# A change to a kernel

A Trainium2 kernel in raw Bass. Each change is traced through the code before it is run; then its result is given, and at the end why.

## The inputs

From the reference program:

~~~python
kernel_name = 'mk_prb_d2_jaxref_r8_d1cbe7'
~~~

The reference program's inputs, by name, type and shape:

~~~text
L0_attn_tokens: float32 [8, 512, 128]
L0_attn_wq: float32 [8, 128, 64]
L0_attn_wk: float32 [8, 128, 64]
L0_attn_wv: float32 [8, 128, 64]
L0_attn_wo: float32 [8, 64, 128]
L0_attn_w_lr: float32 [128, 2]
L0_attn_w_target: float32 [128, 128]
L0_attn_w_gates: float32 [128, 8]
L0_attn_rms_w: float32 [128]
L0_ffn_gate_w: float32 [16, 128]
L0_ffn_gate_bias: float32 [16]
L0_ffn_w1: float32 [16, 64, 128]
L0_ffn_w2: float32 [16, 128, 64]
L0_ffn_w3: float32 [16, 64, 128]
L0_ffn_ws1: float32 [64, 128]
L0_ffn_ws2: float32 [128, 64]
L0_ffn_ws3: float32 [64, 128]
L1_attn_Wq: float32 [128, 128]
L1_attn_Wk: float32 [128, 128]
L1_attn_Wv: float32 [128, 128]
L1_attn_Wo: float32 [128, 128]
L1_ffn_Wqkv: float32 [6, 128, 3072]
L1_ffn_q_scale: float32 [6, 64]
L1_ffn_k_scale: float32 [6, 64]
L1_ffn_Wo: float32 [6, 1024, 128]
L1_ffn_ln_g: float32 [6, 128]
L1_ffn_ln_b: float32 [6, 128]
L1_ffn_W1: float32 [6, 128, 682]
L1_ffn_b1: float32 [6, 682]
L1_ffn_W2: float32 [6, 341, 128]
L1_ffn_b2: float32 [6, 128]
~~~

## The kernel

This version passes the check below. Parts that the changes do not touch are left out, as marked.

~~~python
from contextlib import ExitStack
import numpy as np
import concourse.bass as bass
from concourse import mybir
F32 = mybir.dt.float32
BF16 = mybir.dt.bfloat16
ALU = mybir.AluOpType
ACT = mybir.ActivationFunctionType
AX = mybir.AxisListType
P = 128
D = 128
B, N = 8, 512
T = N // P
NEG = -1.0e30
BANKS, BANK = 8, 512
H0, E0 = 8, 64
PAIRS0 = H0 * E0 // P
EXPERTS, INTER, GROUPS, TOPK, TOPG = 16, 64, 4, 4, 2
CH0 = EXPERTS * INTER // P
H1, E1 = 16, 8
HG = 4
DEPTH, HL, EL, WIN = 6, 16, 64, 32
INNER = HL * EL
PAIRSL = INNER // P
DI = int(D * 4 * 2 / 3)
CW = [114, 114, 113]
QK_SCALE = 8.0
LN_EXP = "natural_log_exp_and_others"
TINY = 2.0 ** 24
LN_TINY_HALF = 12.0 * float(np.log(2.0))
class Steps:
    def __init__(self, sem, keys, past=()):
        self.sem, self.keys, self.past = sem, list(keys), set(past)
        self.at = {k: n + 1 for n, k in enumerate(self.keys)}
        self.n = len(self.keys)
        assert len(self.at) == self.n
        self.sent = 0
    def prime(self, eng, but=0):
        if self.n > but:
            eng.sem_inc(self.sem, self.n - but)
        self.sent = self.n - but
    def value(self, it, key):
        return (it + 1) * self.n + self.at[key]
    def before(self, it, key):
        return it * self.n + self.at[key]
    def wait(self, eng, it, key):
        if key not in self.past:
            eng.wait_ge(self.sem, self.value(it, key))
    def wait_before(self, eng, it, key):
        if key not in self.past:
            eng.wait_ge(self.sem, self.before(it, key))
    def done(self, ins, key):
        assert self.keys[self.sent % self.n] == key, (key, self.keys[self.sent % self.n])
        self.sent += 1
        ins.then_inc(self.sem, 1)
def settle(eng, passed):
    eng.sem_inc(passed, 1)
class Ring:
    def __init__(self, filled, slots, banks=BANKS):
        self.steps = Steps(filled, [key for key, _ in slots])
        self.banks = banks
        self.index = {key: n for n, (key, _) in enumerate(slots)}
        self.readers = [r for _, r in slots]
    def bank(self, key):
        return self.index[key] % self.banks
    def take(self, pe, it, key):
        n = self.index[key]
        if n >= self.banks:
            for steps, k in self.readers[n - self.banks]:
                steps.wait(pe, it, k)
        else:
            last = max(m for m in range(len(self.readers)) if m % self.banks == n % self.banks)
            for steps, k in self.readers[last]:
                steps.wait_before(pe, it, k)
        return self.bank(key)
    def freed(self, key):
        n = self.index[key]
        if n >= self.banks:
            return [(steps, steps.n + steps.at[k]) for steps, k in self.readers[n - self.banks] if k not in steps.past]
        last = max(m for m in range(len(self.readers)) if m % self.banks == n % self.banks)
        return [(steps, steps.at[k]) for steps, k in self.readers[last] if k not in steps.past]
    def take_both(self, pe, it, keys, also=()):
        latest = {}
        for steps, at in [*also, *(one for key in keys for one in self.freed(key))]:
            latest[steps] = max(at, latest.get(steps, at))
        for steps, at in latest.items():
            pe.wait_ge(steps.sem, it * steps.n + at)
        return [self.bank(key) for key in keys]
    def full(self, eng, it, key):
        self.steps.wait(eng, it, key)
        return self.bank(key)
class Chain:
    def __init__(self, eng, sem, n, once=False):
        self.eng, self.sem, self.n, self.sent, self.once = eng, sem, n, 0, once
    def link(self, it, ins):
        ins.then_inc(self.sem, 1)
        self.sent += 1
        self.eng.wait_ge(self.sem, self.sent if self.once else it * self.n + self.sent)
    def end(self):
        assert self.sent == self.n, self.sent
        self.sent = 0
PARITIES = 2
WK = 2 * WIN
MOVES = [6, 8, 8, 8]
def turn(t):
    return [("t", t, j) for j in range(4)]
def score(t):
    return [("sa", t)] + [("s", t, p) for p in range(PARITIES)]
def turn_probs(t):
    return [("pt", t, k) for k in range(2)]
def output(t):
    return [("oa", t)] + [("o", t, p) for p in range(PARITIES)]
def hidden_chunks():
    return [(a, c) for c in range(3) for a in ("gate", "up")]
def step(name):
    kind, *at = name.split(".")
    return (kind, *(int(n) for n in at))
BODY = [step(name) for name in """
# ... lines 119 to 127 left out
OF_LAST = (turn(3) + turn_probs(2) + score(3) + [("w", 3)] + output(2) + turn_probs(3) + output(3)
           + [("y",), ("xt",), ("xn",)] + hidden_chunks() + [("y2",)])
TRIPS = DEPTH * B
class Shared:
    def __init__(self, nc, ctx):
        def sb(name, shape, dt=F32):
            return ctx.enter_context(nc.sbuf_tensor(name, shape, dt))
        self.ident = sb("ident", [P, P])
        self.identb = sb("identb", [P, P], BF16)
        self.maskc = sb("maskc", [P, P], BF16)
        self.maskw = sb("maskw", [P, 2, WK], BF16)
        self.eps5 = sb("eps5", [P, 1])
        self.epst = sb("epst", [P, 1])
        self.lnt = sb("lnt", [P, 1])
        self.passed = ctx.enter_context(nc.semaphore("passed"))
        self.state = sb("state", [P, B + 1, N + 1])
        self.psum = [ctx.enter_context(nc.psum_tensor(f"psum{b}", [P, BANK], F32)) for b in range(BANKS)]
def routing():
    return [("rt", k) for k in range(ROUTE)]
def expert_chunks(chunks):
    return [step for c in chunks for step in
            ([("h1", c), ("g", c - 1), ("h3", c)] if c else [("h1", c), ("h3", c)])]
def projections():
    return [(a, p) for p in range(PAIRS0) for a in "qk"] + [("v", t) for t in range(T)]
def wide_heads(extra):
    out = []
    for n in range(UNITS0 + PV_LAG0):
        if n - TURN_LAG0 in range(UNITS0):
            out.append(("at", n - TURN_LAG0))
        if n < UNITS0:
            out.append(("as", n))
        if n >= PV_LAG0:
            m = n - PV_LAG0
            out.append(("ap", m))
            if m % T == T - 1:
                out.append(("oc", m // T))
        out += extra.get(n, [])
    return out
def narrow_heads():
    out = []
    for r in range(RANKS):
        first, second, third = [[("bs", r + 1, i)] if r + 1 < RANKS else [] for i in reversed(range(1, T))]
        out += [("bn", 0)] + first if r == 0 else first + rest_of(r - 1)
        out += [("bt", r, 0)] + second + [("bt", r, 1), ("bp", r, 0)] + third + [("bp", r, 1), ("bt", r, 2)]
        out += [("bo", r - 1)] if r else []
        out += [("bn", r + 1)] if r + 1 < RANKS else []
    return out
def rest_of(r):
    return [("bp", r, 2), ("bp", r, 3), ("oe", r)]
def scores_of(r):
    return [[("bs", r, i)] for i in reversed(range(1, T))]
def flat(parts):
    return [step for part in parts for step in part]
ROUTE = 13
UNITS0 = PAIRS0 * T
TURN_LAG0, PV_LAG0 = 2, 3
PROBS0, PROBTS0 = 3, 2
RANKS = 4
ACC = BANKS - 1
QUAD = 4
EARLY = 7
SPLIT = {2 * n + 2: [("rt", EARLY + n)] for n in range(ROUTE - EARLY)}
CLOSE = {UNITS0 + 1: [("h1", 0)]}
EXPERT = ([("gs",), ("h3", 0), ("h1", 1), ("ag",), ("h3", 1), ("cq", 0), ("g", 0), ("ab",), ("h1", 2), ("g", 1),
           ("h3", 2), ("cq", 1)] + expert_chunks(range(3, CH0 + 1))
          + [("ya",), ("nx", 0), ("nx", 1), ("nx", 2), ("xt",), ("tt",), ("y",)])
FIRST = [("nx", 0), ("nx", 1), ("nx", 2), ("xt",), ("tt",)]
HEAD = [("gr",)] + projections() + [("rt", n) for n in range(EARLY)] + wide_heads({**SPLIT, **CLOSE}) + EXPERT
LAST_RANK = RANKS - 1
LAST = ([("ln",), ("x1t",), ("q1",), ("k1",), ("v1",)] + flat(scores_of(0)) + narrow_heads() + rest_of(LAST_RANK)
        + [("bo", LAST_RANK), ("ot",), ("y1",)])
PROJECTED = projections()
LOOP = (PROJECTED[:2] + [("ln",)] + PROJECTED[2:4] + [("gr",)] + PROJECTED[4:5] + [("x1t",), ("rt", 0), ("rt", 1)] + PROJECTED[5:6]
        + [("rt", 2), ("rt", 3), ("rt", 4), ("q1",), ("k1",), ("v1",)] + PROJECTED[6:7] + [("bs", 0, 3)] + PROJECTED[8:9]
        + [("bs", 0, 2)] + PROJECTED[9:10] + [("bs", 0, 1)] + PROJECTED[7:8] + PROJECTED[10:] + narrow_heads()
        + wide_heads({**SPLIT, **CLOSE, 0: rest_of(LAST_RANK) + [("rt", 5)], 1: [("bo", LAST_RANK), ("rt", 6)], 3: [("ot",)],
                      5: [("y1",)]}) + EXPERT)
class Buffers0:
    def __init__(self, nc, ctx):
        def sb(name, shape, dt=F32):
            return ctx.enter_context(nc.sbuf_tensor(name, shape, dt))
        GR = H0 + EXPERTS
        self.maskc_f, self.maskw_f = sb("maskc_f", [P, P]), sb("maskw_f", [P, 2, WK])
        self.wq, self.wk, self.wv = (sb(n, [P, H0 * E0]) for n in ("wq", "wk", "wv"))
        self.wo = sb("wo", [P, PAIRS0, D])
        self.wgr = sb("wgr", [P, GR])
        self.rmsw, self.gbias = sb("rmsw", [P, 1]), sb("gbias", [P, EXPERTS])
        self.w1, self.w3 = sb("w1", [P, (EXPERTS + 1) * INTER]), sb("w3", [P, (EXPERTS + 1) * INTER])
        self.w2 = sb("w2", [P, CH0 + 1, D])
        self.sel, self.sel0 = sb("sel", [P, CH0 // QUAD, P]), sb("sel0", [P, P])
        self.tie16, self.tie4 = sb("tie16", [P, EXPERTS, EXPERTS]), sb("tie4", [P, GROUPS, GROUPS])
        self.hmq, self.hmk, self.kone = sb("hmq", [P, RANKS]), sb("hmk", [P, RANKS]), sb("kone", [P, RANKS])
        self.wq1, self.wk1 = sb("wq1", [P, D]), sb("wk1", [P, D])
        self.wv1, self.wo1 = sb("wv1", [P, D]), sb("wo1", [P, D])
        self.xin, self.xr, self.xn, self.tn = (sb(n, [P, T, D]) for n in ("xin", "xr", "xn", "tn"))
        self.stats, self.mv = sb("stats", [P, T, 6]), sb("mv", [P, T, 2])
        self.stats1, self.mv1 = sb("stats1", [P, T, 6]), sb("mv1", [P, T, 2])
        self.lnv, self.rstd, self.ms, self.lnm, self.rrms, self.lnv1, self.rstd1 = (
            sb(n, [P, T]) for n in ("lnv", "rstd", "ms", "lnm", "rrms", "lnv1", "rstd1"))
        self.xnT, self.tT = sb("xnT", [P, N]), sb("tT", [P, N])
        self.egr, self.sig = sb("egr", [P, T, GR]), sb("sig", [P, T, GR])
        self.biased, self.gmax = sb("biased", [P, T, EXPERTS]), sb("gmax", [P, T, GROUPS])
        self.gt4, self.eq4 = sb("gt4", [P, T, GROUPS, GROUPS]), sb("eq4", [P, T, GROUPS, GROUPS])
        self.rank4, self.keep, self.pen = (sb(n, [P, T, GROUPS]) for n in ("rank4", "keep", "pen"))
        self.kept = sb("kept", [P, T, EXPERTS])
        self.rank16 = sb("rank16", [P, T, EXPERTS])
        self.qT, self.kT = sb("qT", [P, PAIRS0, N]), sb("kT", [P, PAIRS0, N])
        self.v = sb("v", [P, T, H0 * E0])
        self.negmax = sb("negmax", [P, UNITS0, 2])
        self.prob, self.probT = sb("prob", [P, PROBS0, 2, N]), sb("probT", [P, PROBTS0, 2, N])
        self.sums, self.rsum = sb("psums", [P, T, H0]), sb("rsum", [P, T, H0])
        self.gain, self.gT = sb("gain", [P, T, PAIRS0, 32]), sb("gT", [P, N])
        self.oT = sb("oT", [P, PAIRS0, N])
        self.act1, self.hT = sb("act1", [P, 2, N]), sb("hT", [P, CH0 + 1, N])
        self.x1, self.x1n, self.x1T = sb("x1", [P, T, D]), sb("x1n", [P, T, D]), sb("x1T", [P, N])
        self.qz1, self.kz1 = sb("qz1", [P, RANKS, N]), sb("kz1", [P, RANKS, N])
        self.v1a = sb("v1a", [P, T, H1, 32])
        self.nm = sb("nm", [P, 2, T, P])
        self.pb = sb("pb", [P, 2, RANKS, N])
        self.oz, self.rec1, self.on = sb("oz", [P, 2, N]), sb("rec1", [P, RANKS, T, RANKS]), sb("on", [P, T, D])
        self.oT1, self.sumout = sb("oT1", [P, N]), sb("sumout", [P, T, D])
        self.const_loaded, self.const_made = (ctx.enter_context(nc.semaphore(n)) for n in ("const_loaded", "const_made"))
def pass0(nc, io, sh, ctx):
    buf = Buffers0(nc, ctx)
    for order, trips, first, name in ((FIRST, 1, 0, "n"), (HEAD, 1, 0, "h"), (LOOP, B - 1, 1, "m"), (LAST, 1, B, "l")):
        with ExitStack() as inner:
            mixed_layer(nc, io, sh, buf, inner, order, trips, first, name)
def mixed_layer(nc, io, sh, buf, ctx, order, trips, first, name):
# ... lines 256 to 267 left out
    qz1, kz1, v1a, nm, pb, oz, rec1, on = buf.qz1, buf.kz1, buf.v1a, buf.nm, buf.pb, buf.oz, buf.rec1, buf.on
# ... lines 269 to 271 left out
    GR = H0 + EXPERTS
    has = set(order)
    def sem(what):
        return ctx.enter_context(nc.semaphore(what + "_" + name))
    EVERY = set(FIRST) | set(LOOP)
    def steps(what, step_of):
        found = lambda keys: [x for x in map(step_of, keys) if x is not None]
        keys = found(order)
        return Steps(sem(what) if keys else None, keys, set(found(EVERY)) - set(keys))
    def named(**kinds):
        return lambda key: kinds.get(key[0])
    def placed(*kinds):
        return lambda key: key if key[0] in kinds else None
    def each(kind, n):
        keys = [(key[1:], x) for key in order if key[0] == kind for x in range(n)]
        past = {(key[1:], x) for key in EVERY if key[0] == kind for x in range(n)} - set(keys)
        return keys, past
    def counted(what, kind, n):
        keys, past = each(kind, n)
        return Steps(sem(what) if keys else None, keys, past)
# ... lines 292 to 302 left out
    augmented = steps("augmented", placed("bn"))
    normed_b = steps("normed_b", placed("bo"))
    multiplied = steps("multiplied", lambda key: key[1] if key[0] == "h3" and key[1] < CH0 else None)
    gated = steps("gated", lambda key: key[1] if key[0] == "g" or key == ("h3", CH0) else None)
# ... lines 307 to 318 left out
    link, rlink, passed = sem("link"), sem("rlink"), sh.passed
    def slots_of(key):
        kind, at = key[0], key[1:]
# ... lines 322 to 333 left out
        if kind in freed:
# ... lines 335 to 337 left out
        if kind in ("xt", "gr", "q", "k", "v", "x1t", "v1", "ot", "ag"):
# ... lines 339 to 345 left out
    ring = Ring(sem("filled"), slots, BANKS - 1) if slots else None
# ... lines 347 to 350 left out
    def chunk(c):
        return P if c < CH0 else INTER
    def unit(n):
        p, i = divmod(n, T)
        return p, i, (i + 1) * P
# ... lines 356 to 358 left out
    ALL_LOADED = 16 * (len(loads) + 7)
    ALL_MADE = 11
    opening = order is FIRST
    tokens = "s (t p) d -> p (s t) d"
    def each_trip(eng, body):
        if trips == 1:
            body(0, first)
        else:
            for it in range(trips):
                body(it, it + first)
    with nc.Block() as block:
        @block.sync
        def _(sp):
            if opening:
# ... lines 373 to 379 left out
                sp.dma_start(tie4[:, :, :], io["tie4"].partition_broadcast(P)).then_inc(const_loaded, 16)
                sp.dma_start(w2[:, 0:CH0, :], io["w2"]).then_inc(const_loaded, 16)
                sp.dma_start(w2[0:INTER, CH0, :], io["ws2"]).then_inc(const_loaded, 16)
                return
            if ("y1",) in has:
                sp.sem_inc(stored, 16)
            def body(it, s):
                if ("y",) in has:
# ... lines 388 to 394 left out
                    sp.dma_start(xr[:, :, :], io["x"][own].rearrange(tokens, p=P)).then_inc(xr_loaded, 16)
                if ("y1",) in has:
                    moved.wait(sp, it, "sum")
                    settle(sp, passed)
                    done = slice(s - 1, s)
                    sp.dma_start(io["sums"][done].rearrange(tokens, p=P), sumout[:, :, :]).then_inc(stored, 16)
            each_trip(sp, body)
            if ("y1",) in has:
                sp.wait_ge(stored, 16 * trips + 16)
        @block.gpsimd
        def _(pool):
            if not opening:
                return
            for dst, value in ((eps5[:, :], 1e-5), (epst[:, :], float(np.finfo(np.float32).eps)),
                               (sh.lnt[:, :], LN_TINY_HALF), (v1a[:, :, :, :], 0.0), (nm[:, :, :, :], 0.0),
                               (gain[:, :, :, :], 0.0), (state[:, :, :], 0.0)):
                nc.gpsimd.memset(dst, value).then_inc(const_made, 1)
            pool.wait_ge(const_made, 7)
            nc.gpsimd.memset(v1a[:, :, :, E1:E1 + 1], 1.0).then_inc(const_made, 1)
# ... lines 414 to 416 left out
            nc.gpsimd.tensor_copy(sh.maskw[:, :, :], buf.maskw_f[:, :, :]).then_inc(const_made, 1)
        @block.tensor
        def _(pe):
            if opening:
                pe.wait_ge(const_loaded, ALL_LOADED)
                pe.wait_ge(const_made, ALL_MADE)
            ring.steps.prime(pe)
            outs.prime(pe)
            def take(it, *keys, also=()):
                return [psum[b] for b in ring.take_both(pe, it, keys, also)]
            def turn4(it, key, src):
                ps, = take(it, key)
                for t in range(T):
                    last = nc.tensor.transpose(ps[:, t * P:(t + 1) * P], src(t), ident[:, :])
                ring.steps.done(last, key)
            def product(it, key, lhsT, rhs, m=P):
                ps, = take(it, key)
                ring.steps.done(nc.tensor.matmul(ps[0:m, :], lhsT, rhs, start=True, stop=True), key)
            def output(ps, tiles):
                for t in tiles:
                    yt = ps[:, t * D:(t + 1) * D]
                    for p in range(PAIRS0):
                        nc.tensor.matmul(yt, oT[:, p, t * P:(t + 1) * P], wo[:, p, :], start=(p == 0), stop=False)
                    for c in range(CH0 + 1):
                        m = chunk(c)
                        last = nc.tensor.matmul(yt, hT[0:m, c, t * P:(t + 1) * P], w2[0:m, c, :],
                                                start=False, stop=(c == CH0))
                return last
            def free_acc(it, out):
                if out in before_out:
                    evicted.wait(pe, it, before_out[out])
                else:
                    evicted.wait_before(pe, it, ("oc", PAIRS0 - 1))
            def fill(it, key):
                kind, at = key[0], key[1:]
                if kind == "xt":
                    pe.wait_ge(normed.sem, normed.value(it, "xn"))
                    settle(pe, passed)
                    turn4(it, key, lambda t: xn[:, t, :])
                elif kind == "tt":
                    pe.wait_ge(normed.sem, normed.value(it, "tn"))
                    settle(pe, passed)
                    turn4(it, key, lambda t: tn[:, t, :])
# ... lines 460 to 465 left out
                elif kind in ("q", "k"):
                    w = wq if kind == "q" else wk
                    if key == PROJECTED[0]:
                        pe.wait_ge(moved.sem, moved.before(it, "tT"))
                        settle(pe, passed)
                    product(it, key, w[:, at[0] * P:(at[0] + 1) * P], tT[:, :])
                elif kind == "v":
                    product(it, key, tT[:, at[0] * P:(at[0] + 1) * P], wv[:, :])
                elif kind == "as":
                    p, i, nk = unit(at[0])
                    if i == 0:
                        pe.wait_ge(copied.sem, copied.value(it, ("k", p)))
                        settle(pe, passed)
                    banks = take(it, (*key, 0), (*key, 1))
# ... lines 480 to 486 left out
                elif kind == "at":
                    p, i, nk = unit(at[0])
                    for e in range(2):
                        pe.wait_ge(exped.sem, exped.value(it, (at, e)))
                        settle(pe, passed)
                        ps, = take(it, (*key, e))
# ... lines 493 to 495 left out
                        ring.steps.done(last, (*key, e))
                elif kind == "ap":
                    p, i, nk = unit(at[0])
                    if i == 0:
                        free_acc(it, ("oc", p))
                        settle(pe, passed)
                    if at[0] == 0:
                        pe.wait_ge(copied.sem, copied.value(it, ("v", T - 1)))
                        settle(pe, passed)
                    pe.wait_ge(turned_v.sem, turned_v.value(it, ("at", at[0])))
                    pe.wait_ge(turned_s.sem, turned_s.value(it, ("at", at[0])))
                    settle(pe, passed)
                    for j in range(i + 1):
                        for e in range(2):
                            h = 2 * p + e
                            last = nc.tensor.matmul(acc[64 * e:64 * e + 64, i * P:(i + 1) * P],
                                                    v[:, j, h * E0:(h + 1) * E0],
                                                    probT[:, at[0] % PROBTS0, e, j * P:(j + 1) * P],
                                                    start=(i == 0 and j == 0), stop=(j == i), skip_group_check=True)
                    if i == T - 1:
                        outs.done(last, ("oc", p))
                elif kind == "ag":
                    pe.wait_ge(routed.sem, routed.value(it, "comb"))
                    pe.wait_ge(moved.sem, moved.value(it, "gain"))
                    settle(pe, passed)
                    turn4(it, key, lambda t: gain[:, t, :, :].rearrange("p b h -> p (b h)"))
                elif kind == "ab":
                    pe.wait_ge(copied.sem, copied.value(it, ("ag",)))
                    settle(pe, passed)
                    banks = take(it, *((*key, p) for p in range(PAIRS0)))
                    for p in range(PAIRS0):
                        rows = slice(32 * p, 32 * p + 32)
                        ring.steps.done(nc.tensor.matmul(banks[p][:, :], sel0[rows, :], gT[rows, :], start=True, stop=True),
                                        (*key, p))
                elif kind in ("h1", "h3"):
                    c, m = at[0], chunk(at[0])
                    product(it, key, (w1 if kind == "h1" else w3)[:, c * P:c * P + m], xnT[:, :], m)
                elif kind == "cq":
                    if at[0] == 0:
                        pe.wait_ge(copied.sem, copied.value(it, ("ag",)))
                        settle(pe, passed)
                    banks = take(it, *((*key, b) for b in range(QUAD)))
                    for b in range(QUAD):
                        rows = slice(32 * b, 32 * b + 32)
                        ring.steps.done(nc.tensor.matmul(banks[b][:, :], sel[rows, at[0], :], gT[rows, :], start=True, stop=True),
                                        (*key, b))
                elif kind == "ya":
                    pe.wait_ge(gained.sem, gained.value(it, ((), PAIRS0 - 1)))
                    pe.wait_ge(gated.sem, gated.value(it, CH0))
                    settle(pe, passed)
                    ps, = take(it, key)
                    ring.steps.done(output(ps, range(2)), key)
                elif kind == "y":
                    outs.done(output(psum[ring.bank(("ya",))], range(2, T)), key)
                elif kind == "x1t":
                    pe.wait_ge(normed.sem, normed.value(it, "x1n"))
                    settle(pe, passed)
                    turn4(it, key, lambda t: x1n[:, t, :])
                elif kind == "q1":
                    pe.wait_ge(copied.sem, copied.value(it, ("x1t",)))
                    settle(pe, passed)
                    product(it, key, wq1[:, :], x1T[:, :])
                elif kind == "k1":
                    product(it, key, wk1[:, :], x1T[:, :])
                elif kind == "v1":
                    ps, = take(it, key)
                    for t in range(T):
                        last = nc.tensor.matmul(ps[:, t * D:(t + 1) * D], x1T[:, t * P:(t + 1) * P], wv1[:, :],
                                                start=True, stop=True)
                    ring.steps.done(last, key)
                elif kind == "bs":
                    r, i = at
                    nk = (i + 1) * P
                    if i == T - 1:
                        pe.wait_ge(qspread.sem, qspread.value(it, ((), r)))
                        pe.wait_ge(kspread.sem, kspread.value(it, ((), r)))
                        settle(pe, passed)
                    banks = take(it, *((*key, g) for g in range(RANKS)))
                    for g in range(RANKS):
                        rows = slice(32 * g, 32 * g + 32)
                        nc.tensor.matmul(banks[g][:, 0:nk], qz1[rows, r, i * P:(i + 1) * P], kz1[rows, r, 0:nk],
                                         start=True, stop=False, skip_group_check=True)
                    if i == 1:
                        for g in range(RANKS):
                            rows = slice(32 * g, 32 * g + 32)
                            nc.tensor.matmul(banks[g][:, 2 * P:3 * P], qz1[rows, r, 0:P], kz1[rows, r, 0:P],
                                             start=False, stop=False, skip_group_check=True)
                    tiles = 2 if i == 1 else 1
                    for g in range(RANKS):
                        own = banks[g][:, i * P:(i + tiles) * P].rearrange("p (t n) -> p t n", t=tiles)
                        ring.steps.done(nc.tensor.matmul(own, identb[:, :], maskc[:, :].unsqueeze(1).to_broadcast([P, tiles, P]),
                                                         start=False, stop=True, skip_group_check=True), (*key, g))
                elif kind == "bn":
                    r = at[0]
                    pe.wait_ge(maxed_b.sem, maxed_b.value(it, ((r, 1), RANKS - 1)))
                    settle(pe, passed)
                    turn4(it, key, lambda t: nm[:, r % 2, t, :])
                elif kind == "bt":
                    r, j = at
                    if j == 0:
                        pe.wait_ge(augmented.sem, augmented.value(it, ("bn", r)))
                        settle(pe, passed)
                    banks = take(it, *((*key, g) for g in range(RANKS)))
                    for g in range(RANKS):
                        rows = slice(32 * g, 32 * g + 32)
                        nc.tensor.matmul(banks[g][:, 0:N - j * P], kz1[rows, r, j * P:(j + 1) * P], qz1[rows, r, j * P:N],
                                         start=True, stop=False, skip_group_check=True)
                    if j == 2:
# ... lines 604 to 612 left out
                elif kind == "bp":
# ... lines 614 to 617 left out
                    if at == (0, 0):
                        pe.wait_ge(copied.sem, copied.value(it, ("v1",)))
                        settle(pe, passed)
                    pe.wait_ge(exped_b.sem, exped_b.value(it, ((r, min(j, 2)), RANKS - 1)))
                    settle(pe, passed)
                    for g in range(RANKS):
# ... lines 624 to 633 left out
                elif kind == "ot":
                    pe.wait_ge(normed_b.sem, normed_b.value(it, ("bo", RANKS - 1)))
                    settle(pe, passed)
                    turn4(it, key, lambda t: on[:, t, :])
                elif kind == "y1":
                    pe.wait_ge(copied.sem, copied.value(it, ("ot",)))
                    settle(pe, passed)
                    ps, = take(it, key)
# ... lines 642 to 645 left out
            def body(it, s):
                for key in order:
                    fill(it, key)
            each_trip(pe, body)
        @block.scalar
        def _(act):
# ... lines 652 to 658 left out
            def full(it, key):
                return psum[ring.full(act, it, key)]
            def rsqrt(it, key, out, tmp, src, scale, eps):
                chain.link(it, nc.scalar.activation(tmp, src, ACT.Ln, bias=eps[:, 0:1], scale=scale))
                rooted.done(nc.scalar.activation(out, tmp, ACT.Exp, scale=-0.5), key)
            def read(it, key):
# ... lines 665 to 709 left out
                elif kind == "h1":
                    c, m = at[0], chunk(at[0])
                    if c >= 2:
                        gated.wait(act, it, c - 2)
                        settle(act, passed)
                    silued.done(nc.scalar.activation(act1[0:m, c % 2, :], full(it, key)[0:m, :], ACT.Silu), c)
# ... lines 716 to 737 left out
            def body(it, s):
                for key in order:
                    read(it, key)
                chain.end()
            each_trip(act, body)
        @block.vector
        def _(dve):
# ... lines 745 to 751 left out
            V = nc.vector
# ... lines 753 to 755 left out
            def full(it, key):
                return psum[ring.full(dve, it, key)]
            def moments(it, src, stats, mv, key):
                for t in range(T):
                    last = V.bn_stats(stats[:, t, :], src[:, t, :])
                chain.link(it, last)
                settle(dve, passed)
                for t in range(T):
                    last = V.bn_aggr(mv[:, t, :], stats[:, t, :])
                measured.done(last, key)
            def normalize(it, dst, src, mv, scale, key, root, norm):
                measured.wait(dve, it, key)
                rooted.wait(dve, it, root)
                for t in range(T):
                    last = V.tensor_scalar(dst[:, t, :], src[:, t, :], mv[:, t, 0:1], scale[:, t:t + 1],
                                           ALU.subtract, ALU.mult)
                normed.done(last, norm)
            def rank(it, values, gt, eq, tie, out, n):
                other = values.unsqueeze(2).to_broadcast([P, T, n, n])
                own = values.unsqueeze(3).to_broadcast([P, T, n, n])
                V.tensor_tensor(gt, other, own, ALU.is_gt)
                yield
                chain.link(it, V.tensor_tensor(eq, other, own, ALU.is_equal))
                yield
                chain.link(it, V.tensor_tensor(eq, eq, tie[:, :, :].unsqueeze(1).to_broadcast([P, T, n, n]), ALU.mult))
                yield
                chain.link(it, V.tensor_tensor(gt, gt, eq, ALU.add))
                yield
                chain.link(it, V.tensor_reduce(out[:, :, :], gt, AX.X, ALU.add))
# ... lines 785 to 807 left out
            def work(it, s, key):
# ... lines 809 to 848 left out
                elif kind == "gs":
                    exped.wait(dve, it, ((UNITS0 - 1,), 1))
                    settle(dve, passed)
                    chain.link(it, V.reciprocal(rsum[:, :, :], sums[:, :, :]))
                    wide = [P, T, PAIRS0, H0]
                    moved.done(V.tensor_tensor(gain[:, :, :, 0:H0], rsum[:, :, :].unsqueeze(2).to_broadcast(wide),
                                               sig[:, :, 0:H0].unsqueeze(2).to_broadcast(wide), ALU.mult), "gain")
                elif kind == "ab":
                    for p in range(PAIRS0):
                        evicted.wait(dve, it, ("oc", p))
                        settle(dve, passed)
                        gained.done(V.tensor_tensor(oT[:, p, :], full(it, (*key, p))[:, :], oT[:, p, :], ALU.mult), (at, p))
                elif key == ("h3", CH0):
                    m = chunk(CH0)
                    silued.wait(dve, it, CH0)
                    settle(dve, passed)
                    gated.done(V.tensor_tensor(hT[0:m, CH0, :], full(it, key)[0:m, :], act1[0:m, CH0 % 2, :], ALU.mult), CH0)
                elif kind == "h3":
                    c = at[0]
                    silued.wait(dve, it, c)
                    settle(dve, passed)
                    multiplied.done(V.tensor_tensor(act1[:, c % 2, :], full(it, key)[:, :], act1[:, c % 2, :], ALU.mult), c)
                elif kind == "g":
# ... lines 872 to 874 left out
                    settle(dve, passed)
                    gated.done(V.tensor_tensor(hT[:, c, :], hT[:, c, :], act1[:, c % 2, :], ALU.mult), c)
                elif kind == "y":
                    dve.wait_ge(xr_loaded, (it + 1) * 16)
                    outs.wait(dve, it, key)
                    settle(dve, passed)
                    moved.done(V.tensor_tensor(x1[:, :, :], psum[ring.bank(("ya",))][:, :].rearrange("p (t d) -> p t d", t=T),
                                               xr[:, :, :], ALU.add), "x1")
                elif kind == "ln":
                    moved.wait_before(dve, it, "x1")
                    settle(dve, passed)
                    moments(it, x1, buf.stats1, buf.mv1, "var1")
                    normalize(it, x1n, x1, buf.mv1, rstd1, "var1", "rstd1", "x1n")
                elif kind == "k1":
                    ps = full(it, key)
                    for r in range(RANKS):
                        kspread.done(V.tensor_scalar(kz1[:, r, :], ps[:, :], hmk[:, r:r + 1], kone[:, r:r + 1], ALU.mult, ALU.add),
                                     (at, r))
                elif kind == "bs":
                    r, i = at
                    for g in range(RANKS):
                        col = 32 * g + E1 * ((r + 1) % RANKS)
                        scores = full(it, (*key, g))
                        last = V.tensor_reduce(nm[:, r % 2, i, col:col + 1], scores[:, 0:(i + 1) * P], AX.X, ALU.max, negate=True)
                        if i == 1:
                            last = V.tensor_reduce(nm[:, r % 2, 0, col:col + 1], scores[:, 2 * P:3 * P], AX.X, ALU.max,
                                                   negate=True)
                        maxed_b.done(last, (at, g))
                elif kind == "bn":
                    r = at[0]
                    augmented.done(V.tensor_tensor(qz1[:, r, :], full(it, key)[:, :], qz1[:, r, :], ALU.add), key)
                    if r == 0:
                        copied.wait(dve, it, ("x1t",))
                        settle(dve, passed)
                        own = slice(s - 1, s)
                        V.tensor_copy(state[0:D // 2, own, 0:N].rearrange("p s n -> p (s n)"), x1T[0:D // 2, :])
                        V.tensor_copy(state[D // 2:D, own, 1:N + 1].rearrange("p s n -> p (s n)"), x1T[D // 2:D, :])
                elif kind == "bo":
                    r = at[0]
                    src = full(it, key)[:, :].rearrange("p (t g c) -> p t g c", t=T, g=RANKS)
                    chain.link(it, V.reciprocal(rec1[:, r, :, :], src[:, :, :, E1]))
                    heads = on[:, :, :].rearrange("p t (g r e) -> p t g r e", g=RANKS, r=RANKS)
                    normed_b.done(V.tensor_tensor(heads[:, :, :, r, :], src[:, :, :, 0:E1],
                                                  rec1[:, r, :, :].unsqueeze(3).to_broadcast([P, T, RANKS, E1]), ALU.mult), key)
                elif kind == "y1":
                    ps = full(it, key)
                    settle(dve, passed)
                    dve.wait_ge(stored, it * 16 + 16)
                    settle(dve, passed)
                    moved.done(V.tensor_tensor(sumout[:, :, :], ps[:, :].rearrange("p (t d) -> p t d", t=T), x1[:, :, :],
                                               ALU.add), "sum")
            def body(it, s):
                for key in order:
                    work(it, s, key)
                chain.end()
            each_trip(dve, body)
def pass1(nc, io, sh, ctx):
    buf = Buffers(nc, ctx)
    transformer(nc, io, sh, buf, ctx, BODY)
    transformer(nc, io, sh, buf, ctx, OF_LAST)
class Buffers:
    def __init__(self, nc, ctx):
        def sb(name, shape, dt=F32):
            return ctx.enter_context(nc.sbuf_tensor(name, shape, dt))
        self.wqkv, self.wol = sb("wqkv", [P, 3 * INNER]), sb("wol", [P, PAIRSL, D])
        self.w1l, self.w2l = sb("w1l", [P, 2 * DI]), sb("w2l", [P, 3, D])
        self.b1l = sb("b1l", [P, 2, 3])
        self.lng, self.lnb, self.b2l = sb("lng", [P, 1]), sb("lnb", [P, 1]), sb("b2l", [P, 1])
        self.qks = sb("qks", [P, 2, DEPTH, EL])
        self.rot = sb("rot", [P, 4, T, EL])
        self.rots = sb("rots", [P, 4, T, EL])
        self.xw = sb("xw", [P, N + 1])
        self.xm = sb("xm", [P, N + 1])
        self.least = sb("least", [P, 1])
        self.sq = sb("sq", [P, 2, BANK])
        self.ss, self.ssc = sb("ss", [P, 2, 2 * HL]), sb("ssc", [P, 2, 2 * HL])
        self.lns, self.rn = sb("lns", [P, 2 * HL]), sb("rn", [P, 2, 2 * HL])
        self.cs = sb("cs", [P, 2, 4, 2, BANK])
        self.qk = sb("qk", [P, 4, BANK])
        self.qTl = sb("qTl", [P, 2, PAIRSL, P])
        self.kTl = sb("kTl", [P, PAIRSL, WIN + N])
        self.vl = sb("vl", [P, T, PARITIES, BANK])
        self.vw = sb("vw", [P, 2, 3, BANK])
        self.negmaxl = sb("negmaxl", [P, 2, PAIRSL, PARITIES])
        self.probl = sb("probl", [P, 2, PAIRSL, PARITIES, WK])
        self.pT = sb("pT", [P, PAIRSL, P])
        self.suml, self.rs = sb("suml", [P, 2, PAIRSL, PARITIES]), sb("rs", [P, 2, PAIRSL, PARITIES])
        self.oTl = sb("oTl", [P, PAIRSL, N])
        self.stats, self.mv = sb("statsl", [P, T, 6]), sb("mvl", [P, T, 2])
        self.lnv, self.rstd = sb("lnvl", [P, T]), sb("rstdl", [P, T])
        self.x2, self.x2T = sb("x2", [P, T, D]), sb("x2T", [P, N])
        self.gel, self.hf = sb("gel", [P, 2, N]), sb("hf", [P, 3, N])
        self.qkv_loaded = [ctx.enter_context(nc.semaphore(f"qkv_loaded{j}")) for j in range(6)]
        self.o_loaded, self.ffn_loaded, self.rot_loaded, self.made = (
            ctx.enter_context(nc.semaphore(n)) for n in ("o_loaded", "ffn_loaded", "rot_loaded", "made"))
        self.vmoved = [ctx.enter_context(nc.semaphore(f"vmoved{t}")) for t in range(T)]
def transformer(nc, io, sh, buf, ctx, order):
# ... lines 972 to 980 left out
    def sem(name):
        return ctx.enter_context(nc.semaphore(name + ("_tail" if last_part else "")))
    def steps(name, step_of):
        found = lambda keys: [x for x in map(step_of, keys) if x is not None]
        keys = found(order)
        return Steps(sem(name), keys, set(found(BODY)) - set(keys))
    def place(*kinds, only=lambda where: True):
        return lambda key: key[1:] if key[0] in kinds and only(key[1:]) else None
    def last_of(kind, step):
        return lambda key: step if key[0] == kind else None
# ... lines 991 to 1016 left out
    link, rlink, passed = sem("linkl"), sem("rlinkl"), sh.passed
    def readers(key):
        kind, at = key[0], key[1:]
# ... lines 1020 to 1042 left out
    ring = Ring(sem("filledl"), [(key, readers(key)) for key in order if key[0] not in ("n", "w", "sa", "oa")])
    def wait_made(steps, eng, it, key, before):
        (steps.wait_before if before else steps.wait)(eng, it, key)
    rest_at = lambda l, s: bass.ds((s + B - 1) % B + 1 - (l * B + s + TRIPS - 1) // TRIPS, 1)
    rest_loads = lambda l, s: (l * B + s + B - 1) // B + 1
    def values(t, w, p):
        if (w, p) in ((1, 0), (3, 1)):
            return vl[64 * p:64 * p + 64, t, p, :]
        return vw[64 * p:64 * p + 64, t % 2, {0: 0, 2: 1}.get(w, 2), :]
    with nc.Block() as block:
        @block.sync
        def _(sp):
            def load_output(layer):
                sp.dma_start(wol[:, :, :], io["wol"][layer].rearrange("l (c p) d -> p (l c) d", p=P)).then_inc(o_loaded, 16)
            def load_ffn(layer):
                sp.dma_start(w1l[:, :], io["w1l"][layer].rearrange("l p n -> p (l n)")).then_inc(ffn_loaded, 16)
                for dst, name in ((lng, "lng"), (lnb, "lnb"), (b2l, "b2l")):
                    sp.dma_start(dst[:, :], io[name][layer].rearrange("l p -> p l")).then_inc(ffn_loaded, 16)
                at = 0
                for c, m in enumerate(CW):
                    sp.dma_start(w2l[0:m, c, :], io["w2l"][layer][:, at:at + m, :].rearrange("l p d -> p (l d)")
                                 ).then_inc(ffn_loaded, 16)
                    for a in range(2):
                        sp.dma_start(b1l[0:m, a, c:c + 1], io["b1l"][layer][:, a * DI + at:a * DI + at + m]
                                     .rearrange("l p -> p l")).then_inc(ffn_loaded, 16)
                    at += m
            def load_qkv(layer, j):
                cols = slice(j * BANK, (j + 1) * BANK)
                sp.dma_start(wqkv[:, cols], io["wqkv"][layer][:, :, cols].rearrange("l p n -> p (l n)")
                             ).then_inc(qkv_loaded[j], 16)
# ... lines 1073 to 1122 left out
        FFN_LOADS = 4 + 3 * 3
# ... lines 1124 to 1177 left out
            def score_half(t, banks, pairs):
                last = [None, None]
                for c in pairs:
                    for w in range(4):
                        for p in range(PARITIES):
                            rows = slice(64 * p, 64 * p + 64)
                            last[p] = nc.tensor.matmul(
                                banks[p][WIN * w:WIN * w + WIN, c * WK:(c + 1) * WK],
                                qTl[rows, t % 2, c, WIN * w:WIN * w + WIN],
                                kTl[rows, c, t * P + WIN * w:t * P + WIN * w + WK],
                                start=False, stop=True, skip_group_check=True)
                return last
# ... lines 1190 to 1368 left out
        def _(dve):
# ... lines 1370 to 1372 left out
            V = nc.vector
            chain = Chain(dve, link, LINKS1)
            HALF = D // 2
            def unshift(ins_of, it_rows=((0, HALF, 0), (HALF, D, 1))):
                for a, b, d in it_rows:
                    last = ins_of(a, b, d)
                return last
            def sum_squares(it, piece):
                squared.wait(dve, it, piece)
                j = piece[1]
                summed.done(V.tensor_reduce(ss[:, piece[0] % 2, 8 * j:8 * j + 8], sq[:, j % 2, :].rearrange("p (h c) -> p h c", c=EL),
                                            AX.X, ALU.add), piece)
            def scale_tables(l):
                for a in range(2):
                    for b in (2 * a, 2 * a + 1):
                        V.tensor_tensor(rots[:, b, :, :], rot[:, b, :, :], qks[:, a, bass.ds(l, 1), :].to_broadcast([P, T, EL]),
                                        ALU.mult).then_inc(scaled, 1)
            def center(it, t, p):
                maxed.wait(dve, it, (t, p))
                centered.done(V.tensor_tensor(
                    probl[:, t % 2, :, p, :], psum[ring.bank(("s", t, p))][:, :].rearrange("p (c k) -> p c k", k=WK),
                    negmaxl[:, t % 2, :, p].unsqueeze(2).to_broadcast([P, PAIRSL, WK]), ALU.add), (t, p))
            def total(it, t, p):
                exped.wait(dve, it, (t, p))
                totalled.done(V.tensor_reduce(suml[:, t % 2, :, p], probl[:, t % 2, :, p, :], AX.X, ALU.add), (t, p))
# ... lines 1398 to 1477 left out
def pass2(nc, io, sh, ctx):
    ident, state, psum = sh.ident, sh.state, sh.psum
    def sb(name, shape, dt=F32):
        return ctx.enter_context(nc.sbuf_tensor(name, shape, dt))
    def sem(name):
        return ctx.enter_context(nc.semaphore(name))
    xf, sums, out = sb("xf", [P, N]), sb("sums_in", [P, T, D]), sb("outs", [P, T, D])
    straight, turned, added, loaded, stored = (sem(n) for n in ("straight", "turned", "added", "loaded", "stored2"))
    passed = sh.passed
    tokens = "s (t p) d -> p (s t) d"
    with nc.Block() as block:
        @block.sync
        def _(sp):
            sp.sem_inc(stored, 16)
            with sp.Fori(0, B) as s:
                sp.wait_ge(added, s + 1)
                settle(sp, passed)
                sp.dma_start(sums[:, :, :], io["sums"][bass.ds(s, 1)].rearrange(tokens, p=P)).then_inc(loaded, 16)
                sp.wait_ge(added, s + 2)
                settle(sp, passed)
                sp.dma_start(io["out"][bass.ds(s, 1)].rearrange(tokens, p=P), out[:, :, :]).then_inc(stored, 16)
            sp.wait_ge(stored, 16 * B + 16)
        @block.scalar
        def _(act):
            with act.Fori(0, B) as s:
                act.wait_ge(turned, s + 1)
                one = bass.ds(s, 1)
                nc.scalar.copy(xf[0:D // 2, :], state[0:D // 2, one, 0:N].rearrange("p s n -> p (s n)"))
                nc.scalar.copy(xf[D // 2:D, :], state[D // 2:D, one, 1:N + 1].rearrange("p s n -> p (s n)")
                               ).then_inc(straight, 1)
        @block.tensor
        def _(pe):
            pe.sem_inc(turned, 1)
            with pe.Fori(0, B) as s:
                pe.wait_ge(straight, s + 1)
                pe.wait_ge(added, s + 1)
                for t in range(T):
                    last = nc.tensor.transpose(psum[0][:, t * P:(t + 1) * P], xf[:, t * P:(t + 1) * P], ident[:, :])
                last.then_inc(turned, 1)
        @block.vector
        def _(dve):
            dve.sem_inc(added, 1)
            with dve.Fori(0, B) as s:
                dve.wait_ge(turned, s + 2)
                dve.wait_ge(loaded, s * 16 + 16)
                dve.wait_ge(stored, s * 16 + 16)
                nc.vector.tensor_tensor(out[:, :, :], psum[0][:, :].rearrange("p (t d) -> p t d", t=T), sums[:, :, :],
                                        ALU.add).then_inc(added, 1)
LINKS0 = {"n": 1, "h": 18, "m": 23, "l": 5}
LINKS1 = 1
def build(nc, io):
    with ExitStack() as ctx:
        sh = Shared(nc, ctx)
        with ExitStack() as inner:
            pass0(nc, io, sh, inner)
        with ExitStack() as inner:
            pass1(nc, io, sh, inner)
        with ExitStack() as inner:
            pass2(nc, io, sh, inner)
# ... lines 1537 to 1552 left out
def masks():
    q, k = np.arange(P)[:, None], np.arange(P)[None, :]
    causal = np.where(k <= q, 0.0, NEG)
    r, own = np.arange(WK)[None, :], q % WIN
    later = np.where((own <= r) & (r <= own + WIN), 0.0, NEG)
    first = np.where((q < WIN) & (r < WIN), NEG, later)
    return causal.astype(np.float32), np.stack([first, later], 1).astype(np.float32)
def kernel(**inputs):
# ... lines 1561 to 1599 left out
    io = {k[3:]: nc.dram_tensor(k, v.shape, mybir.dt.from_np(v.dtype), kind="ExternalInput").ap()
          for k, v in arrays.items()}
    io["out"] = nc.dram_tensor("out", (B, N, D), F32, kind="ExternalOutput").ap()
    io["sums"] = nc.dram_tensor("sums", (B, N, D), F32, kind="Internal").ap()
# ... lines 1604 to 1607 left out
~~~

## The check

Each version is built for the chip and then run in the instruction-level simulator with its race detector on. The run must end, and the outputs must be finite and agree with the reference within bounds. A version can fail by a data race, a semaphore race, a deadlock, NaN or inf, wrong values, a read of memory that it has not written, or a refusal by the build. The simulator fills memory that was never written with NaN and refuses most reads of bytes that still belong to an earlier tile.

## Change 1, to the kernel above

~~~diff
--- before.py
+++ after.py
@@ -162,10 +162,14 @@
             if m % T == T - 1:
                 out.append(("oc", m // T))
         out += extra.get(n, [])
-    return out
-def narrow_heads():
+    return [key for key in out if key not in LAST_PV]
+def narrow_heads(units=()):
     out = []
     for r in range(RANKS):
+        if units and r == LAST_RANK:
+            out += units[0:1] + rest_of(r - 1) + [("bt", r, 0), ("bt", r, 1), ("bp", r, 0), ("bt", r, 2), ("bp", r, 1)]
+            out += units[1:] + [("bo", r - 1)] + rest_of(r)
+            continue
         first, second, third = [[("bs", r + 1, i)] if r + 1 < RANKS else [] for i in reversed(range(1, T))]
         out += [("bn", 0)] + first if r == 0 else first + rest_of(r - 1)
         out += [("bt", r, 0)] + second + [("bt", r, 1), ("bp", r, 0)] + third + [("bp", r, 1), ("bt", r, 2)]
@@ -183,25 +187,27 @@
 TURN_LAG0, PV_LAG0 = 2, 3
 PROBS0, PROBTS0 = 3, 2
 RANKS = 4
+LAST_RANK = RANKS - 1
 ACC = BANKS - 1
 QUAD = 4
 EARLY = 7
+FIRST_UNITS = [("as", 0), ("at", 0), ("as", 1)]
+LAST_PV = [("ap", UNITS0 - 1), ("oc", PAIRS0 - 1)]
 SPLIT = {2 * n + 2: [("rt", EARLY + n)] for n in range(ROUTE - EARLY)}
 CLOSE = {UNITS0 + 1: [("h1", 0)]}
-EXPERT = ([("gs",), ("h3", 0), ("h1", 1), ("ag",), ("h3", 1), ("cq", 0), ("g", 0), ("ab",), ("h1", 2), ("g", 1),
+EXPERT = ([("gs",), ("h3", 0), ("h1", 1), ("ag",), ("h3", 1), ("cq", 0)] + LAST_PV + [("g", 0), ("ab",), ("h1", 2), ("g", 1),
            ("h3", 2), ("cq", 1)] + expert_chunks(range(3, CH0 + 1))
           + [("ya",), ("nx", 0), ("nx", 1), ("nx", 2), ("xt",), ("tt",), ("y",)])
 FIRST = [("nx", 0), ("nx", 1), ("nx", 2), ("xt",), ("tt",)]
 HEAD = [("gr",)] + projections() + [("rt", n) for n in range(EARLY)] + wide_heads({**SPLIT, **CLOSE}) + EXPERT
-LAST_RANK = RANKS - 1
 LAST = ([("ln",), ("x1t",), ("q1",), ("k1",), ("v1",)] + flat(scores_of(0)) + narrow_heads() + rest_of(LAST_RANK)
         + [("bo", LAST_RANK), ("ot",), ("y1",)])
 PROJECTED = projections()
 LOOP = (PROJECTED[:2] + [("ln",)] + PROJECTED[2:4] + [("gr",)] + PROJECTED[4:5] + [("x1t",), ("rt", 0), ("rt", 1)] + PROJECTED[5:6]
         + [("rt", 2), ("rt", 3), ("rt", 4), ("q1",), ("k1",), ("v1",)] + PROJECTED[6:7] + [("bs", 0, 3)] + PROJECTED[8:9]
-        + [("bs", 0, 2)] + PROJECTED[9:10] + [("bs", 0, 1)] + PROJECTED[7:8] + PROJECTED[10:] + narrow_heads()
-        + wide_heads({**SPLIT, **CLOSE, 0: rest_of(LAST_RANK) + [("rt", 5)], 1: [("bo", LAST_RANK), ("rt", 6)], 3: [("ot",)],
-                      5: [("y1",)]}) + EXPERT)
+        + [("bs", 0, 2)] + PROJECTED[9:10] + [("bs", 0, 1)] + PROJECTED[7:8] + PROJECTED[10:] + narrow_heads(FIRST_UNITS)
+        + [key for key in wide_heads({**SPLIT, **CLOSE, 0: [("rt", 5)], 1: [("rt", 6)], 2: [("bo", LAST_RANK)] + SPLIT[2], 3: [("ot",)],
+                                      5: [("y1",)]}) if key not in FIRST_UNITS] + EXPERT)
 class Buffers0:
     def __init__(self, nc, ctx):
         def sb(name, shape, dt=F32):
@@ -432,11 +438,14 @@
             def product(it, key, lhsT, rhs, m=P):
                 ps, = take(it, key)
                 ring.steps.done(nc.tensor.matmul(ps[0:m, :], lhsT, rhs, start=True, stop=True), key)
-            def output(ps, tiles):
+            def output(ps, tiles, ready=None):
                 for t in tiles:
                     yt = ps[:, t * D:(t + 1) * D]
                     for p in range(PAIRS0):
                         nc.tensor.matmul(yt, oT[:, p, t * P:(t + 1) * P], wo[:, p, :], start=(p == 0), stop=False)
+                    if ready:
+                        ready()
+                        ready = None
                     for c in range(CH0 + 1):
                         m = chunk(c)
                         last = nc.tensor.matmul(yt, hT[0:m, c, t * P:(t + 1) * P], w2[0:m, c, :],
@@ -541,10 +550,12 @@
                                         (*key, b))
                 elif kind == "ya":
                     pe.wait_ge(gained.sem, gained.value(it, ((), PAIRS0 - 1)))
-                    pe.wait_ge(gated.sem, gated.value(it, CH0))
                     settle(pe, passed)
                     ps, = take(it, key)
-                    ring.steps.done(output(ps, range(2)), key)
+                    def hidden_ready():
+                        pe.wait_ge(gated.sem, gated.value(it, CH0))
+                        settle(pe, passed)
+                    ring.steps.done(output(ps, range(2), hidden_ready), key)
                 elif kind == "y":
                     outs.done(output(psum[ring.bank(("ya",))], range(2, T)), key)
                 elif kind == "x1t":
@@ -900,15 +911,15 @@
                             last = V.tensor_reduce(nm[:, r % 2, 0, col:col + 1], scores[:, 2 * P:3 * P], AX.X, ALU.max,
                                                    negate=True)
                         maxed_b.done(last, (at, g))
-                elif kind == "bn":
-                    r = at[0]
-                    augmented.done(V.tensor_tensor(qz1[:, r, :], full(it, key)[:, :], qz1[:, r, :], ALU.add), key)
-                    if r == 0:
+                    if at == (1, 1):
                         copied.wait(dve, it, ("x1t",))
                         settle(dve, passed)
                         own = slice(s - 1, s)
                         V.tensor_copy(state[0:D // 2, own, 0:N].rearrange("p s n -> p (s n)"), x1T[0:D // 2, :])
                         V.tensor_copy(state[D // 2:D, own, 1:N + 1].rearrange("p s n -> p (s n)"), x1T[D // 2:D, :])
+                elif kind == "bn":
+                    r = at[0]
+                    augmented.done(V.tensor_tensor(qz1[:, r, :], full(it, key)[:, :], qz1[:, r, :], ALU.add), key)
                 elif kind == "bo":
                     r = at[0]
                     src = full(it, key)[:, :].rearrange("p (t g c) -> p t g c", t=T, g=RANKS)
~~~

### Trace

1. Hunks in order.
   - `wide_heads` drops the keys in `LAST_PV`. `narrow_heads` gains `units`, with a special order for r = 3.
   - `LAST_RANK` moves up. `FIRST_UNITS` and `LAST_PV` are new, `EXPERT` receives `LAST_PV` after `("cq", 0)`, and `LOOP` is reordered. These touch ring banks 0 to 6, ACC (bank 7), `prob`, `probT`, `pb`, `oz`, `oT` and the key order of the ring's `Steps`.
   - `output` gains `ready`, and "ya" moves its `gated` wait behind the first four `oT`/`wo` matmuls.
   - The copies of `x1T` into `state` move on DVE from "bn" 0 to "bs" (1, 1).

2. Names and key sets. `LAST_PV` and `LAST_RANK` are read inside functions first called at `HEAD`, after both are assigned.
   - HEAD: `wide_heads` loses ("ap", 15) and ("oc", 3), and `EXPERT` supplies each once.
   - LOOP: `narrow_heads(FIRST_UNITS)` supplies as 0, at 0 and as 1, and the filter removes those three from `wide_heads`. It also supplies `rest_of(3)`, whose old copy at extra 0 is gone.
   - Extra 2 would overwrite `SPLIT[2]`, but the new entry is `[("bo", 3)] + SPLIT[2]`, so ("rt", 7) survives. The rt keys run 5, 6, 7, 8 in order.
   - LAST calls `narrow_heads()` with an empty tuple and keeps its old order, its own `rest_of(3)` and bo 3.

   The set of keys per trip is unchanged, so `LINKS0` and the ring's slot count stay.

3. New LOOP tail: ..., bt 2 2, bo 1, bn 3, as 0, bp 2 2, bp 2 3, oe 2, bt 3 0, bt 3 1, bp 3 0, bt 3 2, bp 3 1, at 0, as 1, bo 2, bp 3 2, bp 3 3, oe 3, rt 5, rt 6, as 2, bo 3, rt 7, at 1, as 3, ap 0, ot. Could a wait point forward in this order? PE, ScalarE and VectorE walk the same `order`.
   - as 0 waits for `copied.value(it, ("k", 0))`, from a projection at the trip's start.
   - at 0 waits for `exped` of unit 0, which as 0 feeds well before.
   - bt 3 0 waits for `augmented` ("bn", 3), earlier.
   - bo 3 follows oe 3, and ot waits for `normed_b` bo 3, which DVE meets before at 1.

   No printed wait needs a later key.

4. Ring banks. as 0 takes two slots. Counting back over bn 3, bo 1 and the four slots of bt 2 2, and taking four per bs group, the seventh slot back is bs 3 1's last, then bt 2 2's first. Their consumers precede as 0 in the order. Across the groups bt 3 0, bt 3 1 and bt 3 2, a slot seven back lies in an earlier group, never in the one being taken. `Ring.take_both` recomputes its waits from the new indices. `slots_of` is partly left out, so its reader lists cannot be checked.

5. `pb` has two slots. Formerly bp 3 1 preceded bt 3 2; now bt 3 2 precedes it. Does the exp of bt 3 2 overwrite data still needed? With slots alternating over successive bt, bt 3 2 shares a slot with bt 3 0, read by bp 3 0. PE issues bp 3 0 before bt 3 2, and the Trainium skill's TensorE page says matmuls complete in program order, so `filled` for bt 3 2 covers bp 3 0. bt 3 1 sits in the other slot. bt 3 0 still follows `rest_of(2)`, so the bp 2 2 and bp 2 3 reads are past. The slot expression itself is on left-out lines. On an alternating layout the new order has room.

6. `prob` (3 slots) and `probT` (2 slots). at k must follow ap k−2, and as k must follow at k−3.
   - at 0 writes slot 0 of `probT`, last read by the previous trip's ap 14. at 1 writes slot 1, last read by ap 15. Both are earlier on PE even with ap 15 moved into `EXPERT`.
   - as 0 writes `prob` slot 0, last read by at 15 (15 % 3 = 0), earlier. as 1 uses slot 1, read by at 13.
   - In the middle, at 5 follows ap 3 and as 5 follows at 2.
   - At the end, at 15 falls at n = 17, and nothing after it in the trip rewrites slot 1 before ap 15 reads it.

   PE order carries each of these to the `filled` increment.

7. ACC. Does as 0 or at 0 disturb it? They take ring banks 0 to 6 only. bp 3 accumulates until oe 3, and ap 0 comes later with `free_acc(it, ("oc", 0))`. ap 15 has start False, as before; between ap 14 and ap 15 come gs, h3 0, h1 1, ag, h3 1 and cq 0, none on bank 7, so its `has_written` bits stand. `evicted.wait_before(it, ("oc", PAIRS0 - 1))` still names the trip's last eviction, because oc 3 remains last. `before_out` is computed on left-out lines.

8. Consumers of moved oc 3. DVE "ab" does `evicted.wait(dve, it, ("oc", p))`, and ab stands after `LAST_PV`. gs waits only for `exped` of unit 15, so it needs no oc. cq 0's four banks are followed by ap 15, which takes no ring slot, so the distances in `EXPERT` stay. h1 2 on ACT waits for `gated` 0, and g 0 follows oc 3; ap 15's own inputs (`turned_v`, `turned_s` of unit 15) do not depend on g 0. No cycle appears. `v`, read by ap 15, is rewritten only after next trip's v projections, later on PE.

9. "ya". The early matmuls for t = 0 read `oT` and `wo`. `gained.value(it, ((), PAIRS0 - 1))` covers all four `oT` rows, since DVE does p = 0 to 3 in order. The first hT matmul comes after `ready()`, which waits for `gated` at CH0, the last gated key. t = 1 has `ready = None`, after the wait has passed. Does start at t = 1 harm t = 0? It clears the bank's bits, but t = 0's group is already closed by then, as the PSUM page requires. The wait inside t = 0's group changes no bits, and no one else touches the bank: `take` was done first. `hidden_ready` is called at once, so its `it` is right.

10. State copies. `at == (1, 1)` occurs once in LOOP and once in LAST, in the r = 0 part of `narrow_heads` (`third`). `copied.wait(dve, it, ("x1t",))` moves along with its `settle`. Could next trip's x1t overwrite `x1T` before the copies read it? x1t's transposes wait for `normed` "x1n", incremented by a DVE instruction later in the queue, and ScalarE/VectorE queues are strict FIFO. The copies still precede many DVE instructions of that trip. `state` is otherwise used only in later blocks, and `own = slice(s - 1, s)` is as it was. No counted step lies on the copies, so `maxed_b` and `augmented` keep their counts.

11. `oz` (2 slots): oe 3 uses slot 1, read earlier by bo 1. Next trip's oe 0 uses slot 0, read by bo 2. bo 2 now comes after as 1 but still before oe 3 and long before the next oe 0. `on` is rewritten by next trip's bo 0, after ot.

12. Weighing. No printed line yields a forward wait, a lost buffer guard or a changed count. The riskiest new access is the exp of bt 3 2 into `pb` before bp 3 1, closed by bp 3 0 standing ahead of bt 3 2 on PE. What remains are guards on left-out lines of `read`, `work` and `slots_of`, where a race would be likeliest. The forecast is a pass.

Verdict before the run: it passes the check (chance of passing: 79 in 100).

### Result

The version passed the check. It also gave the right result on a Trainium2 chip.

## Why change 1 passed

A near version failed with a data race:

~~~text
RaceCondition: Single-core race (core 0)
WRITE(pb) without proper synchronization with prior op READ(pb) which is PE instruction #641, but this WRITE is only synchronized with PE instructions through #637.
Prior Instruction I-1865 :  PE Matmult out=[dt.float32@psum7_set+256:[[512, 32], [1, 256]]] in=[dt.float32@pb_set:[[4096, 128], [1, 256]], dt.float32@v1a_set+1088:[[2048, 128], [1, 32]]] start_tensor_calc=False stop_tensor_calc=False tile_size=(128, 32) tile_position=(0, 0) 
[cut]
~~~

From that version to this one:

~~~diff
--- before.py
+++ after.py
@@ -168,5 +168,5 @@
     for r in range(RANKS):
         if units and r == LAST_RANK:
-            out += units[0:1] + [("bt", r, 0)] + rest_of(r - 1) + [("bt", r, 1), ("bp", r, 0), ("bt", r, 2), ("bp", r, 1)]
+            out += units[0:1] + rest_of(r - 1) + [("bt", r, 0), ("bt", r, 1), ("bp", r, 0), ("bt", r, 2), ("bp", r, 1)]
             out += units[1:] + [("bo", r - 1)] + rest_of(r)
             continue
~~~

The easiest place to break was `pb`, which holds two slots. The two reads of rank 2's last probabilities, bp 2 2 and bp 2 3, now stand inside rank 3's special order. The line `out += units[0:1] + rest_of(r - 1) + [("bt", r, 0), ...` puts them before bt 3 0. PE matmuls complete in program order (the Trainium skill's TensorE page), so the `filled` step of bt 3 0 also covers those reads, whichever slot its exp writes.

The near version had bt 3 0 ahead of `rest_of(r - 1)`. The read in its message fits bp 2 2, g = 0: `v1a` offset 1088 = 2·512 + 64 is tile 2, head 2; the output starts at column 256 of bank 7; the `pb` offset 0 is slot 0. The write was ordered only through PE #637, while the read is #641.

The cut message does not name the writer. It is likely the exp of bt 3 0, since every later bt already followed `rest_of(2)`. The deciding rule, that a write must be ordered after the prior read, comes from the message. PE order comes from the skill page.

The trace in hindsight. The forecast was right. Step 5 decided it with "bt 3 0 still follows `rest_of(2)`", the order that the near version lacked.

Step 7 is false in its list "gs, h3 0, h1 1, ag, h3 1 and cq 0": `CLOSE` also puts ("h1", 0) after ap 14, harmless because it uses a ring bank. Step 2 says "functions first called at `HEAD`": `narrow_heads` is first called in `LAST`. Step 12 names bt 3 2 before bp 3 1 as riskiest; the message points to bt 3 0 against bp 2 2.

Step 5's alternation "over successive bt" and step 11's `oz` slots were guesses over left-out lines. The near run likely means that bt 2 2 and bt 3 0 share a slot, which strict alternation over successive bt would not give. Step 10 is false in "`state` is otherwise used only in later blocks": the opening block's `memset` list also writes `state`, harmless because that block comes before the copies. The pass settles the doubts on `read`, `work` and `slots_of` for the simulator.

To carry over. When a change reorders one engine's steps around a two-slot buffer, list for each producer step the reads still outstanding from the previous round, and check that they are issued before the step whose completion count releases the next write.
